# A change to a kernel

A Trainium2 kernel in raw Bass. Each change is traced through the code before it is run; then its result is given, and at the end why.

## The inputs

The reference program's inputs, by name, type and shape:

~~~text
L0_attn_x: float32 [1, 2048, 256]
L0_ffn_Wg: float32 [8, 256]
L0_ffn_W1: float32 [896, 256]
L0_ffn_W2: float32 [256, 896]
L0_ffn_W3: float32 [896, 256]
L0_ffn_A1: float32 [8, 32, 256]
L0_ffn_B1: float32 [8, 896, 32]
L0_ffn_A2: float32 [8, 32, 896]
L0_ffn_B2: float32 [8, 256, 32]
L0_ffn_A3: float32 [8, 32, 256]
L0_ffn_B3: float32 [8, 896, 32]
L1_attn_w_qkv: float32 [768, 256]
L1_attn_w_o: float32 [256, 256]
L1_ffn_gate_weight: float32 [32, 256]
L1_ffn_gate_up_proj: float32 [32, 192, 256]
L1_ffn_down_proj: float32 [32, 256, 96]
~~~

## The kernel

This version passes the check below. Parts that the changes do not touch are left out, as marked.

~~~python
from contextlib import ExitStack
import concourse.bass as bass
import concourse.bacc as bacc
from concourse import mybir
import numpy as np
F32, F32R, BF16, U32 = mybir.dt.float32, mybir.dt.float32r, mybir.dt.bfloat16, mybir.dt.uint32
ALU = mybir.AluOpType
ACT = mybir.ActivationFunctionType
AX_X = mybir.AxisListType.X
P = 128
T, H = 2048, 256
NT = T // P
NB, BLK = 4, 512
TPB = BLK // P
NC = H // P
F, FT = 896, 896 // P
E0, R0 = 8, 32
# ... lines 18 to 29 left out
PARTS = ((1, 0), (0, 1), (0, 0))
class Signal:
    def __init__(self, sem, events, by=1):
        self.sem, self.by = sem, by
        self.at = {e: n + 1 for n, e in enumerate(events)}
    def after(self, event):
        return self.sem, self.by * self.at[event]
# ... lines 37 to 43 left out
def build(nc, x_tm, x_fm, w13_d, a13_d, b13_d, w2a2_d, b2_d, wg0_d, wqkv_d, wo_d, wg1_d, wgu_d, wdn_d,
          ident_d, identb_d, trimax_d, triexp_d, iota_d, out_d):
    with ExitStack() as ctx:
        def sem(name):
            return ctx.enter_context(nc.semaphore(name))
        def sig(name, events, by=1):
            return Signal(sem(name), list(events), by)
        base = (nc.sbuf_base + 31) // 32 * 32
        cursor = [base]
        def at(name, shape, dt, offset=None):
            size = int(np.prod(shape[1:])) * (2 if dt == BF16 else 4)
            if offset is None:
                offset = cursor[0]
            cursor[0] = (offset + size + 31) // 32 * 32
            return nc.alloc_sbuf_tensor_at(name, list(shape), dt, offset=offset)
        x = at("x", [P, NT, H], F32)
        ident = at("ident", [P, P], F32)
        identb = at("identb", [P, P], BF16)
# ... lines 62 to 69 left out
        R = cursor[0]
        xtb = at("xtb", [P, 2, NC, BLK], F32R, R)
        w13 = at("w13", [P, 2, NC, 2, F], F32R)
        a13 = at("a13", [P, 2, NC, 2, E0 * R0], F32R)
        b13 = at("b13", [P, 2, NC, 2, F], F32R)
        w2a2 = at("w2a2", [P, 2, FT, 2 * H], F32R)
        b2 = at("b2", [P, 2, NC, H], F32R)
        wg0 = at("wg0", [P, NC, E0], F32)
        MA = cursor[0]
        ma = at("ma", [P, 2, 2, 2, NC, BLK], F32R)
        silu0 = at("silu0", [P, 2, BLK], F32)
# ... lines 81 to 101 stand in the diff
        att_t = at("att_t", [P, NC, H], F32)
        nmax_a = at("nmax_a", [P, NC], F32)
        sum_a = at("sum_a", [P, NC], F32)
        rec_a = at("rec_a", [P, NC], F32)
        w13_raw = at("w13_raw", [P, NC, 2, F], F32)
        a13_raw = at("a13_raw", [P, NC, 2, E0 * R0], F32)
        b13_raw = at("b13_raw", [P, NC, 2, F], F32)
        w2a2_raw = at("w2a2_raw", [P, FT, 2 * H], F32)
# ... lines 110 to 117 left out
        probs = at("probs", [P, 4, 2, BLK], F32)
        PR = cursor[0] - 4 * 2 * BLK * 4
        usum = at("usum", [P, BLK], F32)
# ... lines 121 to 163 left out
        ps = nc.alloc_psum_tensor("ps", [P, 8, 512], F32)
# ... lines 165 to 168 left out
        w0_in = {n: sem(f"w0_in_{n}") for n in ("w13", "a13", "b13", "w2a2", "b2")}
# ... lines 170 to 190 left out
        turned_hi = sig("turned_hi", turns)
        turned_lo = sig("turned_lo", turns)
        bb = range(NB)
# ... lines 194 to 208 stand in the diff
        jks = [(b, j, k) for b in bb for j in range(FT) for k in range(3)]
        x2_full = sig("x2_full", jks)
        x2_hi = sig("x2_hi", jks)
        x2_lo = sig("x2_lo", jks)
        down0 = sig("down0", [(b, j) for b in bb for j in range(FT)])
        bc2 = [(b, c) for b in bb for c in range(NC)]
        g_full = sig("g_full", bc2)
        g_hi = sig("g_hi", bc2)
        g_lo = sig("g_lo", bc2)
        out0 = sig("out0", bb)
        bt = [(b, t) for b in bb for t in range(TPB)]
        out0_read = sig("out0_read", bt)
# ... lines 221 to 223 left out
        bm = [(b, m) for b in bb for m in range(4)]
# ... lines 225 to 234 left out
        first_in = [sem(f"first_in{b}") for b in bb]
        stack_in = [sem(f"stack_in{i}") for i in range(2)]
        max_in = [sem(f"max_in{b}") for b in bb]
# ... lines 238 to 282 left out
        logits1 = sig("logits1", bb)
        lg1_shift = sig("lg1_shift", range(2))
        prob_exp = sig("prob_exp", range(2))
        ce_wide = sig("ce_wide", bb)
        ce_ps = sig("ce_ps", bb)
        ce_sb = sig("ce_sb", bb)
# ... lines 289 to 299 left out
        h_lo = sig("h_lo", hjt)
        down1 = sig("down1", hj)
        acc_read = sig("acc_read", [(hf, t) for hf in range(2) for t in range(8)])
# ... lines 303 to 309 stand in the diff
        def tail_turn(r):
            n = r - last_round
            return n // 5 if n >= 0 and n % 5 == 0 and n // 5 < NB - 1 else None
# ... lines 313 to 319 left out
        def _(sp_):
            for b in range(NB):
                sp_.dma_start(x[:, TPB * b:TPB * (b + 1), :], x_tm[:, TPB * b:TPB * (b + 1), :]).then_inc(x_in[b], 16)
            sp_.dma_start(ident[:, :], ident_d).then_inc(consts_in, 16)
            sp_.dma_start(identb[:, :], identb_d).then_inc(consts_in, 16)
# ... lines 325 to 328 left out
            for n, raw, src in (("w13", w13_raw, w13_d), ("a13", a13_raw, a13_d), ("b13", b13_raw, b13_d), ("w2a2", w2a2_raw, w2a2_d),
                                ("b2", b2_raw, b2_d)):
                sp_.dma_start(raw.ap(), src).then_inc(w0_in[n], 16)
            sp_.dma_start(wg0[:, :, :], wg0_d).then_inc(lora_in, 16)
            sp_.wait_ge(*out0_read.after((NB - 1, TPB - 1)))
# ... lines 334 to 381 left out
        def _(pool):
            steps_done = [0]
            def settle(ins):
                steps_done[0] += 1
                ins.then_inc(pool_step, 1)
                pool.wait_ge(pool_step, steps_done[0])
            pool.memset(half_neg[:, :], -0.5).then_inc(pool_const, 1)
            pool.wait_ge(pool_const, 1)
            def rstd(st, b):
                pool.wait_ge(*var_ready.after((st, b)))
                pool.tensor_tensor(ln_rstd[:, b % 2, :], ln_var[:, b % 2, :], half_neg[:, :], ALU.pow) \
                    .then_inc(rstd_ready.sem, 1)
            def max_rows(g, qb):
                n = round_no[g, qb]
                pool.wait_ge(*max_lo.after((g, qb)))
                for h in range(GH):
                    for part in range(2):
                        row = MROW + part
                        pool.dma_start(stack[row:row + 1, g % 2, 0, h, BLK * qb:BLK * (qb + 1)].bitcast(F32)
                                       .rearrange("a (t q) -> a t q", q=P),
                                       mrow[TPB * h:TPB * (h + 1), n % 2, part, :].bitcast(F32)) \
                            .then_inc(max_in[qb], 16)
# ... lines 404 to 410 stand in the diff
                pool.memset(row_fill[:, i, :].bitcast(F32), float(i)).then_inc(fill_ready, 1)
            for i in range(2):
                if i:
# ... lines 414 to 423 left out
            for b in range(NB):
                rstd("C", b)
            for hf in range(2):
                for j in range(JT):
                    n = hj_no(hf, j)
                    pool.wait_ge(*wd_hi.after((hf, j)))
                    settle(pool.tensor_tensor(gu[:, n % 3, 1, :, :, :].rearrange("p a b c -> p (a b c)"),
# ... lines 431 to 433 left out
                    pool.tensor_tensor(dn[:, n % 3, 1, :], dn_raw[:, n % 3, :], dn[:, n % 3, 0, :].bitcast(F32),
                                       ALU.subtract).then_inc(wd_lo.sem, 1)
                    if hf and j == 3:
                        for b in range(2):
                            rstd("D", b)
            for b in range(2, NB):
                rstd("D", b)
        @block.scalar
        def _(act):
            def copy(out, in_):
                return act.activation(out, in_, ACT.Copy)
# ... lines 445 to 448 left out
            def turn_hi(st, b, dst):
                for c in range(NC):
                    act.wait_ge(*turned.after((st, b, c)))
                    copy(dst[:, 0, c, :] if st == "B" else dst[:, 0, c, BLK * b:BLK * (b + 1)], ps[:, turn_bank(st, b, c), :]) \
                        .then_inc(turned_hi.sem, 1)
            for n, raw, part in (("w13", w13_raw, w13), ("a13", a13_raw, a13), ("b13", b13_raw, b13), ("w2a2", w2a2_raw, w2a2),
                                 ("b2", b2_raw, b2)):
                act.wait_ge(w0_in[n], 16)
                copy(part[:, 0], raw.ap()).then_inc(w0_hi.sem, 1)
# ... lines 458 to 471 stand in the diff
                act.activation(exp0[:, :], gap0[:, :], ACT.Exp).then_inc(gap_exp.sem, 1)
                widen(b, ("mask0", "mask1"))
# ... lines 474 to 501 stand in the diff
                turn_hi("C", b, xtc)
                for m in range(4):
                    n = 4 * b + m
# ... lines 505 to 507 left out
                    copy(qk_out[:, n % 2, 0, :], ps[:, m, :]).then_inc(qk_hi.sem, 1)
                for t in range(TPB * b, TPB * (b + 1)):
                    act.wait_ge(*v_ps.after(t))
                    act.wait_ge(v_ones, 1)
                    copy(vaug[:, 0:NT * HEADS * VW].rearrange("p (t h d) -> p t h d", t=NT, d=VW)[:, t, :, 0:HD],
                         ps[:, 4 + t % 2, 0:H].rearrange("p (h d) -> p h d", d=HD)).then_inc(v_ready.sem, 1)
            for s, (g, qb, kt) in enumerate(real):
                off = max(0, kt - TPB * qb) * P
                for p in range(2):
# ... lines 517 to 519 left out
                    act.activation(probs[:, (2 * s + p) % 4, :, off:BLK], ps[:, 2 * p:2 * p + 2, off:BLK], ACT.Exp,
                                   scale=float(HD) ** -0.5).then_inc(exp_done.sem, 1)
                if (g, qb, kt) == (NG - 1, NB - 2, 0):
                    act.wait_ge(wo_in, 16)
                    copy(wo[:, 0, :, :], wo_raw[:, :, :]).then_inc(wo_hi, 1)
                    act.wait_ge(wg1_in, 16)
                    copy(wg1[:, 0, :, :], wg1_raw[:, :, :]).then_inc(wg1_hi, 1)
# ... lines 527 to 529 left out
            def weights_hi(hf, j):
# ... lines 531 to 536 left out
                copy(dn[:, n % 3, 0, :], dn_raw[:, n % 3, :]).then_inc(wd_hi.sem, 1)
            def wide_weights(hf):
                for b in range(2 * hf, 2 * hf + 2):
                    act.wait_ge(*ce_ps.after(b))
                    copy(ce_bc[:, BLK * b:BLK * (b + 1)], ps[:, b % 2, :]).then_inc(ce_sb.sem, 1)
# ... lines 542 to 550 left out
            for i, (hf, j, tb) in enumerate(hjt):
# ... lines 552 to 561 left out
                copy(hpart[:, n % 2, tb, 0, :], hfull[:, tb, :]).then_inc(h_hi.sem, 1)
# ... lines 563 to 565 left out
        def _(dve):
            done = [0]
            def step(ins):
                done[0] += 1
                ins.then_inc(dve_step, 1)
            def settle():
                dve.wait_ge(dve_step, done[0])
            def low(out, full, hi):
                return dve.tensor_tensor(out, full, hi.bitcast(F32), ALU.subtract)
            def layer_norm(st, b, n_prior=None):
# ... lines 576 to 583 left out
                dve.tensor_scalar(ln_var[:, q, :], ln_mv[:, q, :, 1], EPS, None, ALU.add).then_inc(var_ready.sem, 1)
# ... lines 585 to 605 left out
            for b in range(NB):
                for t in range(TPB * b, TPB * (b + 1)):
                    dve.wait_ge(*mix_ready.after(t))
                    dve.tensor_tensor(x[:, t, :], ps[:, 4 + t % 4, 0:H], x[:, t, :], ALU.add).then_inc(mix_read.sem, 1)
                dve.wait_ge(*mix_read.after(TPB * (b + 1) - 1))
                layer_norm("A", b)
                if b == 0:
                    for n, raw, part in (("w13", w13_raw, w13), ("a13", a13_raw, a13), ("b13", b13_raw, b13), ("w2a2", w2a2_raw, w2a2),
                                         ("b2", b2_raw, b2)):
                        dve.wait_ge(*w0_hi.after(n))
                        low(part[:, 1], raw.ap(), part[:, 0]).then_inc(w0_ready.sem, 1)
            def turn_lo(st, b, dst):
                for c in range(NC):
                    dve.wait_ge(*turned_hi.after((st, b, c)))
                    if st == "B":
                        out, hi = dst[:, 1, c, :], dst[:, 0, c, :]
                    else:
                        out, hi = (dst[:, i, c, BLK * b:BLK * (b + 1)] for i in (1, 0))
                    low(out, ps[:, turn_bank(st, b, c), :], hi).then_inc(turned_lo.sem, 1)
            def masks(b):
                dve.wait_ge(*logits0.after(b))
                step(dve.tensor_copy(lg0[:, :, :].rearrange("p t e -> p (t e)"), ps[:, 0, 0:TPB * E0]))
                settle()
                for t in range(TPB):
                    step(dve.max(top0[:, t, :], lg0[:, t, :]))
                settle()
                for t in range(TPB):
                    step(dve.max_index(idx0[:, t, :], top0[:, t, :], lg0[:, t, :]))
                dve.tensor_tensor(gap0[:, :], top0[:, :, 1], top0[:, :, 0], ALU.subtract).then_inc(gap_ready.sem, 1)
                settle()
                step(dve.tensor_copy(idx0f[:, :, :], idx0[:, :, 0:2]))
                settle()
                for k in range(2):
                    step(dve.tensor_tensor(mask0[:, k, :, :], iota[:, None, 0:E0].broadcast_to([P, TPB, E0]),
                                           idx0f[:, :, k:k + 1].broadcast_to([P, TPB, E0]), ALU.is_equal))
                settle()
                step(dve.tensor_tensor(mdiff[:, :, :], mask0[:, 1, :, :], mask0[:, 0, :, :], ALU.subtract))
# ... lines 643 to 650 stand in the diff
                step(dve.tensor_scalar(den0[:, :], exp0[:, :], 1.0, None, ALU.add))
                settle()
                step(dve.reciprocal(rw0[:, 0, :], den0[:, :]))
                settle()
# ... lines 655 to 677 stand in the diff
                    dve.tensor_tensor(x2f[:, c, :], x2u[:, 0, :], x2u[:, 1, :], ALU.add).then_inc(g_full.sem, 1)
# ... lines 679 to 685 stand in the diff
                    xt = x[:, TPB * b + t, :]
                    dve.tensor_tensor(xt, ps[:, 6 + t // 2, H * (t % 2):H * (t % 2 + 1)], xt, ALU.add) \
                        .then_inc(out0_read.sem, 1)
            turn_lo("B", 0, xtb)
            for b in range(NB):
                masks(b)
# ... lines 692 to 716 stand in the diff
                        dve.wait_ge(*silu_ready.after((b, j, k)))
# ... lines 718 to 724 stand in the diff
                            dve.wait_ge(*x2_hi.after((b, j, 0)))
                            low(x2[:, slot, 1, 0, :], x2f[:, 0, :], x2[:, slot, 0, 0, :]).then_inc(x2_lo.sem, 1)
# ... lines 727 to 734 stand in the diff
                    dve.wait_ge(*x2_hi.after((b, j, 1)))
# ... lines 736 to 749 stand in the diff
            layer_norm("B", NB - 1)
            dve.wait_ge(*ln_ready.after(("B", NB - 1)))
            dve.memset(vaug[:, :], 1.0).then_inc(v_ones, 1)
            dve.wait_ge(wqkv_hi, 1)
            low(wqkv[:, 1, :, :], wqkv_raw[:, :, :], wqkv[:, 0, :, :]).then_inc(wqkv_ready, 1)
            for b in range(NB):
                turn_lo("C", b, xtc)
                for m in range(4):
                    n = 4 * b + m
                    dve.wait_ge(*qk_hi.after((b, m)))
                    low(qk_out[:, n % 2, 1, :], ps[:, m, :], qk_out[:, n % 2, 0, :]).then_inc(qk_lo.sem, 1)
            def turned_max(g, qb):
# ... lines 762 to 768 left out
                low(mrow[:, n % 2, 1, :], ps[0:GH * TPB, 7, 0:P], mrow[:, n % 2, 0, :]).then_inc(max_lo.sem, 1)
# ... lines 770 to 778 left out
            def attention_residual(t):
                dve.wait_ge(*proj_ps.after(t))
                dve.tensor_tensor(x[:, t, :], ps[:, proj_bank(t), 0:H], x[:, t, :], ALU.add).then_inc(proj_read.sem, 1)
# ... lines 782 to 784 left out
            for s in range(n_steps):
# ... lines 786 to 813 left out
                if 0 <= r < len(real):
                    if real[r] == (NG - 1, NB - 2, 0):
                        dve.wait_ge(wo_hi, 1)
                        low(wo[:, 1, :, :], wo_raw[:, :, :], wo[:, 0, :, :]).then_inc(wo_ready, 1)
                        dve.wait_ge(wg1_hi, 1)
                        low(wg1[:, 1, :, :], wg1_raw[:, :, :], wg1[:, 0, :, :]).then_inc(wg1_ready, 1)
# ... lines 820 to 937 left out
        def _(pe):
            def product(out, pairs, first=True, last=True, **more):
                n, todo = 0, len(pairs) * len(PARTS)
                for lhs, rhs in pairs:
                    for i, k in PARTS:
                        n += 1
                        mm = pe.matmul(out, lhs(i), rhs(k), start=first and n == 1, stop=last and n == todo, **more)
                return mm
            def turn(st, b, src):
                for c in range(NC):
                    for t in range(TPB):
                        mm = pe.transpose(ps[:, turn_bank(st, b, c), P * t:P * (t + 1)], src[:, TPB * b + t, P * c:P * (c + 1)],
                                          ident[:, :])
                    mm.then_inc(turned.sem, 1)
            for t in range(NT):
                if t % TPB == 0:
                    pe.wait_ge(x_in[t // TPB], 16)
                for c in range(NC):
                    mm = pe.matmul(ps[:, c, 0:H], x[:, t, P * c:P * (c + 1)], x[:, t, :], start=t == 0, stop=t == NT - 1)
                    if t == NT - 1:
                        mm.then_inc(energy_ready.sem, 1)
            pe.wait_ge(consts_in, 80)
            for j in range(NC):
                for c in range(NC):
                    if j == 0:
                        pe.wait_ge(*att_norm.after(c))
                    mm = pe.transpose(ps[:, 2 + j, P * c:P * (c + 1)], attn[:, c, P * j:P * (j + 1)], ident[:, :])
                mm.then_inc(att_tps.sem, 1)
            pe.wait_ge(xfm_in, 16)
            pe.wait_ge(*att_tsb.after(NC - 1))
            for t in range(NT):
                if t >= 4:
                    pe.wait_ge(*mix_read.after(t - 4))
                for j in range(NC):
                    mm = pe.matmul(ps[:, 4 + t % 4, 0:H], xt_in[:, j, P * t:P * (t + 1)], att_t[:, j, :],
                                   start=j == 0, stop=j == NC - 1)
                mm.then_inc(mix_ready.sem, 1)
            pe.wait_ge(lora_in, 16)
            def logits(b):
                for c in range(NC):
                    pe.wait_ge(*turned_lo.after(("B", b, c)))
                for t in range(TPB):
                    n = 0
                    for c in range(NC):
                        for i in (1, 0):
                            mm = pe.matmul(ps[:, 0, E0 * t:E0 * (t + 1)],
                                           xtb[:, i, c, P * t:P * (t + 1)].bitcast(F32), wg0[:, c, :],
                                           start=n == 0, stop=n == 3)
                            n += 1
                mm.then_inc(logits0.sem, 1)
# ... lines 988 to 996 stand in the diff
                    product(ps[:, w, :],
                            [(lambda i, c=c: w13[:, i, c, w, P * j:P * (j + 1)], lambda k, c=c: xtb[:, k, c, :])
                             for c in range(NC)], True, False, skip_group_check=True)
# ... lines 1000 to 1006 stand in the diff
                                 False, True, skip_group_check=True)
                mm.then_inc(mlp_ps.sem, 1)
# ... lines 1009 to 1017 stand in the diff
                for t in range(TPB):
                    mm = product(ps[:, 6 + t // 2, H * (t % 2):H * (t % 2 + 1)],
                                 [(lambda i: x2[:, slot, i, 2, P * t:P * (t + 1)], lambda q: w2a2[:, q, j, 0:H])],
                                 j == 0 and t % 2 == 0, False, skip_group_check=True)
                mm.then_inc(down0.sem, 1)
            def lora_out(b):
                for c in range(NC):
# ... lines 1025 to 1031 stand in the diff
            turn("B", 0, x)
            logits(0)
            for b in range(NB):
                widen(b, ("mask0", "mask1"))
                pe.wait_ge(*wide_sb.after((b, "mask1")))
                if b == 0:
                    pe.wait_ge(*w0_ready.after("w13"))
# ... lines 1039 to 1045 stand in the diff
                    pe.wait_ge(*w0_ready.after("a13"))
                for w in range(2):
                    for c in range(NC):
# ... lines 1049 to 1055 stand in the diff
                        pe.wait_ge(*x2_full.after((b, j - 1, 1)))
# ... lines 1057 to 1086 stand in the diff
                pe.wait_ge(*ln_ready.after(("B", b)))
                if b:
                    for c in range(NC):
# ... lines 1090 to 1092 left out
                for m in range(4):
                    if b:
                        pe.wait_ge(*qk_lo.after((b - 1, m)))
                    product(ps[:, m, :],
                            [(lambda i, c=c: wqkv[:, i, c, P * m:P * (m + 1)],
                              lambda k, c=c: xtc[:, k, c, BLK * b:BLK * (b + 1)]) for c in range(NC)]) \
                        .then_inc(qk_ps.sem, 1)
                for t in range(TPB * b, TPB * (b + 1)):
                    if t >= 2:
                        pe.wait_ge(*v_ready.after(t - 2))
                    product(ps[:, 4 + t % 2, 0:H],
# ... lines 1104 to 1108 left out
            def score_units(s, first, last):
                for u in units_at[s][first:last] if s < len(units_at) else []:
# ... lines 1111 to 1121 left out
                    mm = pe.matmul(ps[:, 4 + n % 2, 0:width], stack[:, g % 2, 0, h, P * qt:P * (qt + 1)],
                                   stack[:, g % 2, 1, h, BLK * kb:BLK * kb + width], start=True, stop=not last)
                    if last:
                        mm = pe.matmul(ps[:, 4 + n % 2, width - P:width], identb[:, :], trimax[:, :],
                                       start=False, stop=True)
                    mm.then_inc(scored.sem, 1)
            def values(r):
# ... lines 1129 to 1134 left out
                for h in range(GH):
                    v0 = (kt * HEADS + GH * g + h) * VW
                    mm = pe.matmul(ps[32 * h:32 * (h + 1), 6, off:BLK], vaug[:, v0:v0 + 32],
                                   probs[:, (2 * r + h // 2) % 4, h % 2, off:BLK],
                                   start=kt == 0, stop=kt == TPB * (qb + 1) - 1, skip_group_check=True)
                mm.then_inc(pv_done.sem, 1)
# ... lines 1141 to 1155 left out
            for s in range(n_steps):
# ... lines 1157 to 1163 left out
                for p in range(2):
                    score_units(s, p, p + 1)
                    if 0 <= r < len(real):
                        if r:
                            pe.wait_ge(*exp_done.after((r - 1, p)))
                        for h in (2 * p, 2 * p + 1):
                            mm = pe.matmul(ps[:, h, off:BLK], stack[:, g % 2, 1, h, P * kt:P * (kt + 1)],
                                           stack[:, g % 2, 0, h, BLK * qb + off:BLK * (qb + 1)],
                                           start=True, stop=not diag)
                            if diag:
                                mm = pe.matmul(ps[:, h, off:off + P], identb[:, :], triexp[:, :],
                                               start=False, stop=True)
                        mm.then_inc(st_ready.sem, 1)
# ... lines 1177 to 1180 left out
                if s in max_at:
# ... lines 1182 to 1184 left out
                    pe.transpose(ps[0:GH * TPB, 7, 0:P], nmx[:, n % 2, :], ident[:, :]).then_inc(max_turned.sem, 1)
                if s in out_at:
                    pe.wait_ge(*u_copied.after(out_at[s]))
                    misc_free(pe, ("out", out_at[s]))
                    for t in range(TPB):
                        mm = pe.transpose(ps[:, 7, P * t:P * (t + 1)], usum[:, P * t:P * (t + 1)], ident[:, :])
                    mm.then_inc(u_turned.sem, 1)
# ... lines 1192 to 1206 left out
            def logits1_of(b):
                pe.wait_ge(*turned_lo.after(("D", b, NC - 1)))
                for t in range(TPB * b, TPB * (b + 1)):
                    at_ = E1 * (t % PAIR)
                    mm = product(ps[:, 7 - b // 2, at_:at_ + E1],
                                 [(lambda i, c=c: xtd[:, i, c, P * t:P * (t + 1)], lambda k, c=c: wg1[:, k, c, :])
                                  for c in range(NC)])
                mm.then_inc(logits1.sem, 1)
# ... lines 1215 to 1226 left out
            def widen_weights(hf):
                for b in range(2 * hf, 2 * hf + 2):
                    pe.wait_ge(*ce_wide.after(b))
                    for t in range(TPB):
                        mm = pe.transpose(ps[:, b % 2, P * t:P * (t + 1)], cex[:, b % 2, t, :], ident[:, :])
                    mm.then_inc(ce_ps.sem, 1)
            def down(hf, j):
# ... lines 1234 to 1238 left out
                for a in range(PAIR):
                    tb, t = a // 4, a % 4
                    mm = product(ps[:, a // 2, H * (a % 2):H * (a % 2 + 1)],
                                 [(lambda i: hpart[:, n % 2, tb, i, P * t:P * (t + 1)], lambda k: dn[:, n % 3, k, :])],
                                 j == 0 and a % 2 == 0, j == JT - 1, skip_group_check=True)
                mm.then_inc(down1.sem, 1)
            pe.wait_ge(*turned_lo.after(("D", NB - 1, NC - 1)))
            pe.wait_ge(*lg1_shift.after(1))
            for hf in range(2):
                for j in range(JT):
                    n = hj_no(hf, j)
                    pe.wait_ge(*wd_lo.after((hf, j)))
                    for tb in range(2):
# ... lines 1252 to 1254 left out
                        for w in range(2):
                            mm = product(ps[:, 4 + 2 * tb + w, :],
                                         [(lambda i, c=c: gu[:, n % 3, i, c, w, :],
                                           lambda k, c=c: xtd[:, k, c, col:col + BLK]) for c in range(NC)])
                        mm.then_inc(gu_ps.sem, 1)
# ... lines 1260 to 1266 left out
def kernel(**inputs):
# ... lines 1268 to 1276 left out
    B = [a["L0_ffn_B1"], a["L0_ffn_B3"]]
# ... lines 1278 to 1306 left out
~~~

## The check

Each version is built for the chip and then run in the instruction-level simulator with its race detector on. The run must end, and the outputs must be finite and agree with the reference within bounds. A version can fail by a data race, a semaphore race, a deadlock, NaN or inf, wrong values, a read of memory that it has not written, or a refusal by the build. The simulator fills memory that was never written with NaN and refuses most reads of bytes that still belong to an earlier tile.

## Change 1, to the kernel above

~~~diff
--- before.py
+++ after.py
@@ -81,21 +81,21 @@
         x2f = at("x2f", [P, 2, BLK], F32)
         x2u = at("x2u", [P, 2, BLK], F32)
         bc = at("bc", [P, 4, BLK], F32)
-        mx = at("mx", [P, 4, TPB, P], F32)
+        bc_mask = at("bc_mask", [P, 2, BLK], BF16)
+        mx = at("mx", [P, 2, TPB, P], F32)
+        mx_mask = at("mx_mask", [P, 2, TPB, P], BF16)
         lg0 = at("lg0", [P, TPB, E0], F32)
         top0 = at("top0", [P, TPB, 8], F32)
         idx0 = at("idx0", [P, TPB, 8], U32)
         idx0f = at("idx0f", [P, TPB, 2], F32)
         mask0 = at("mask0", [P, 2, TPB, E0], F32)
         mdiff = at("mdiff", [P, TPB, E0], F32)
-        mw0 = at("mw0", [P, 2, TPB, E0], F32)
         gap0 = at("gap0", [P, TPB], F32)
         exp0 = at("exp0", [P, TPB], F32)
         den0 = at("den0", [P, TPB], F32)
         rw0 = at("rw0", [P, 2, TPB], F32)
         x2 = at("x2", [P, 2, 2, 3, BLK], F32R)
         B_END = cursor[0]
-        g_part = at("g_part", [P, 2, NC, BLK], F32R, MA)
         xt_in = at("xt_in", [P, NC, T], F32, MA)
         att = at("att", [P, NC, H], F32)
         attn = at("attn", [P, NC, H], F32)
@@ -194,15 +194,17 @@
         logits0 = sig("logits0", bb)
         gap_ready = sig("gap_ready", bb)
         gap_exp = sig("gap_exp", bb)
-        wides = [(b, i) for b in bb for i in ("mask0", "mask1", "rw0", "rw1", "mw0", "mw1")]
+        wides = [(b, i) for b in bb for i in ("mask0", "mask1", "rw0", "rw1")]
         wide = sig("wide", wides)
         wide_ps = sig("wide_ps", wides)
         wide_sb = sig("wide_sb", wides)
         a_ps = sig("a_ps", [(b, w, c) for b in bb for w in range(2) for c in range(NC)])
-        bkwc = [(b, k, w, c) for b in bb for k in range(2) for w in range(2) for c in range(NC)]
-        ma_full = sig("ma_full", bkwc)
-        ma_hi = sig("ma_hi", bkwc)
-        ma_lo = sig("ma_lo", bkwc)
+        bwc = [(b, w, c) for b in bb for w in range(2) for c in range(NC)]
+        ma_full = sig("ma_full", [i + (k,) for i in bwc for k in range(2)])
+        ma_hi = sig("ma_hi", [i + (k,) for i in bwc for k in range(2)])
+        ma_lo = [sig(f"ma_lo{k}", bwc) for k in range(2)]
+        mw_ready = sig("mw_ready", bb)
+        rows2_done = sig("rows2_done", bb)
         jk = [(b, j, k) for b in bb for j in range(FT) for k in range(2)]
         mlp_ps = sig("mlp_ps", jk)
         silu_ready = sig("silu_ready", jk)
@@ -303,7 +305,10 @@
         stored = sem("stored")
         def hj_no(hf, j):
             return hf * JT + j
-        wide_place = {"mask0": (0, 0), "mask1": (1, 1), "rw0": (2, 2), "rw1": (3, 3), "mw0": (0, 4), "mw1": (1, 5)}
+        wide_place = {"mask0": (mx_mask[:, 0], identb, 0, bc_mask[:, 0, :]), "mask1": (mx_mask[:, 1], identb, 1, bc_mask[:, 1, :]),
+                      "rw0": (mx[:, 0], ident, 2, bc[:, 2, :]), "rw1": (mx[:, 1], ident, 3, bc[:, 3, :])}
+        def g_part(b, part, c):
+            return x2[:, (b + 1) * FT % 2, part, c, :]
         def turn_bank(st, b, c):
             return {"B": 0, "C": 6, "O": 4, "D": 2 + 2 * (b % 2)}[st] + c
         last_round = real.index((NG - 1, NB - 1, 0))
@@ -404,7 +409,20 @@
             for b in range(NB):
                 rstd("A", b)
             for b in range(NB):
-                rstd("B", b)
+                for i, (w, c) in enumerate([(w, c) for w in range(2) for c in range(NC)]):
+                    pool.wait_ge(*ma_hi.after((b, w, c, 1)))
+                    pool.tensor_tensor(ma[:, 1, w, 1, c, :], x2u[:, i % 2, :], ma[:, 0, w, 1, c, :].bitcast(F32),
+                                       ALU.subtract).then_inc(ma_lo[1].sem, 1)
+                pool.wait_ge(*wide_sb.after((b, "rw1")))
+                pool.wait_ge(*ma_lo[1].after((b, 1, NC - 1)))
+                if b:
+                    pool.wait_ge(*g_full.after((b - 1, NC - 1)))
+                settle(pool.tensor_tensor(bc[:, 0, :], bc_mask[:, 0, :], bc[:, 2, :], ALU.mult))
+                settle(pool.tensor_tensor(bc[:, 1, :], bc_mask[:, 0, :], bc_mask[:, 1, :], ALU.add))
+                pool.tensor_tensor(bc[:, 1, :], bc[:, 1, :], bc[:, 3, :], ALU.mult).then_inc(mw_ready.sem, 1)
+                if b:
+                    rstd("B", b - 1)
+            rstd("B", NB - 1)
             pool.wait_ge(*out0_read.after((NB - 1, TPB - 1)))
             pool.wait_ge(*rstd_ready.after(("B", NB - 1)))
             for i in range(2):
@@ -458,14 +476,12 @@
             def widen(b, names):
                 for i in names:
                     act.wait_ge(*wide_ps.after((b, i)))
-                    slot, bank = wide_place[i]
+                    _, _, bank, place = wide_place[i]
                     if b and i in ("rw0", "rw1"):
                         act.wait_ge(*x2_full.after((b - 1, FT - 1, 2)))
-                    elif b and i in ("mask0", "mask1"):
-                        act.wait_ge(*g_full.after((b - 1, NC - 1)))
-                    elif i in ("mw0", "mw1"):
-                        act.wait_ge(*ma_full.after((b, 1, 1, NC - 1)))
-                    copy(bc[:, slot, :], ps[:, bank, :]).then_inc(wide_sb.sem, 1)
+                    elif b:
+                        act.wait_ge(*mw_ready.after(b - 1))
+                    copy(place, ps[:, bank, :]).then_inc(wide_sb.sem, 1)
             turn_hi("B", 0, xtb)
             for b in range(NB):
                 act.wait_ge(*gap_ready.after(b))
@@ -474,28 +490,30 @@
                 if b:
                     for c in range(NC):
                         act.wait_ge(*g_full.after((b - 1, c)))
-                        copy(g_part[:, 0, c, :], x2f[:, c, :]).then_inc(g_hi.sem, 1)
-                for i, (k, w, c) in enumerate([(k, w, c) for k in range(2) for w in range(2) for c in range(NC)]):
-                    act.wait_ge(*ma_full.after((b, k, w, c)))
-                    copy(ma[:, 0, w, k, c, :], x2f[:, i % 2, :]).then_inc(ma_hi.sem, 1)
-                widen(b, ("rw0", "rw1", "mw0", "mw1"))
+                        copy(g_part(b - 1, 0, c), x2f[:, c, :]).then_inc(g_hi.sem, 1)
+                for i, (w, c) in enumerate([(w, c) for w in range(2) for c in range(NC)]):
+                    for k, full in enumerate((x2f, x2u)):
+                        act.wait_ge(*ma_full.after((b, w, c, k)))
+                        copy(ma[:, 0, w, k, c, :], full[:, i % 2, :]).then_inc(ma_hi.sem, 1)
                 for j in range(FT):
                     if j >= 2:
                         act.wait_ge(*down0.after((b, j - 2)))
                     elif b:
-                        act.wait_ge(*down0.after((b - 1, FT - 1)))
+                        act.wait_ge(*out0.after(b - 1))
                     for k in range(2):
                         act.wait_ge(*mlp_ps.after((b, j, k)))
                         act.activation(silu0[:, k, :], ps[:, 0, :], ACT.Silu).then_inc(silu_ready.sem, 1)
                         act.wait_ge(*x2_full.after((b, j, k)))
                         copy(x2[:, (b * FT + j) % 2, 0, k, :], x2f[:, k, :]).then_inc(x2_hi.sem, 1)
+                        if (j, k) == (0, 0):
+                            widen(b, ("rw0", "rw1"))
+                    if j == FT - 1 and b < NB - 1:
+                        turn_hi("B", b + 1, xtb)
                     act.wait_ge(*x2_full.after((b, j, 2)))
                     copy(x2[:, (b * FT + j) % 2, 0, 2, :], x2u[:, 0, :]).then_inc(x2_hi.sem, 1)
-                if b < NB - 1:
-                    turn_hi("B", b + 1, xtb)
             for c in range(NC):
                 act.wait_ge(*g_full.after((NB - 1, c)))
-                copy(g_part[:, 0, c, :], x2f[:, c, :]).then_inc(g_hi.sem, 1)
+                copy(g_part(NB - 1, 0, c), x2f[:, c, :]).then_inc(g_hi.sem, 1)
             act.wait_ge(wqkv_in, 16)
             copy(wqkv[:, 0, :, :], wqkv_raw[:, :, :]).then_inc(wqkv_hi, 1)
             for b in range(NB):
@@ -643,8 +661,8 @@
                 settle()
                 for k, src in ((0, mask0[:, 0, :, :]), (1, mdiff[:, :, :])):
                     if b:
-                        dve.wait_ge(*wide_ps.after((b - 1, f"mw{k}")))
-                    dve.tensor_copy(mx[:, k, :, :].rearrange("p t (r e) -> p t r e", e=E0),
+                        dve.wait_ge(*wide_ps.after((b - 1, f"mask{k}")))
+                    dve.tensor_copy(mx_mask[:, k, :, :].rearrange("p t (r e) -> p t r e", e=E0),
                                     src[:, :, None, :].broadcast_to([P, TPB, P // E0, E0])).then_inc(wide.sem, 1)
             def weights(b):
                 dve.wait_ge(*gap_exp.after(b))
@@ -655,23 +673,16 @@
                 step(dve.tensor_tensor(rw0[:, 1, :], exp0[:, :], rw0[:, 0, :], ALU.mult))
                 settle()
                 for k in range(2):
-                    step(dve.tensor_tensor(mw0[:, k, :, :], mask0[:, k, :, :],
-                                           rw0[:, k, :, None].broadcast_to([P, TPB, E0]), ALU.mult))
-                settle()
-                for k in range(2):
                     if b:
                         dve.wait_ge(*wide_ps.after((b - 1, f"rw{k}")))
-                    dve.tensor_copy(mx[:, 2 + k, :, :], rw0[:, k, :, None].broadcast_to([P, TPB, P])) \
+                    dve.tensor_copy(mx[:, k, :, :], rw0[:, k, :, None].broadcast_to([P, TPB, P])) \
                         .then_inc(wide.sem, 1)
-                for k in range(2):
-                    dve.wait_ge(*wide_ps.after((b, f"mask{k}")))
-                    dve.tensor_copy(mx[:, k, :, :].rearrange("p t (r e) -> p t r e", e=E0),
-                                    mw0[:, k, :, None, :].broadcast_to([P, TPB, P // E0, E0])).then_inc(wide.sem, 1)
             def lora_sum(b):
-                dve.wait_ge(*down0.after((b, FT - 1)))
+                dve.wait_ge(*rows2_done.after(b))
+                dve.wait_ge(*mw_ready.after(b))
+                dve.wait_ge(*x2_hi.after((b, FT - 1, 2)))
                 for c in range(NC):
                     for k in range(2):
-                        dve.wait_ge(*wide_sb.after((b, f"mw{k}")))
                         step(dve.tensor_tensor(x2u[:, k, :], ps[:, 2 + 2 * k + c, :], bc[:, k, :], ALU.mult))
                     settle()
                     dve.wait_ge(*x2_hi.after((b, FT - 1, c)))
@@ -679,7 +690,7 @@
                     dve.wait_ge(*g_full.after((b, c)))
                 for c in range(NC):
                     dve.wait_ge(*g_hi.after((b, c)))
-                    low(g_part[:, 1, c, :], x2f[:, c, :], g_part[:, 0, c, :]).then_inc(g_lo.sem, 1)
+                    low(g_part(b, 1, c), x2f[:, c, :], g_part(b, 0, c)).then_inc(g_lo.sem, 1)
             def residual(b):
                 dve.wait_ge(*out0.after(b))
                 for t in range(TPB):
@@ -692,25 +703,18 @@
                 if b:
                     lora_sum(b - 1)
                 weights(b)
-                if b:
-                    residual(b - 1)
-                todo = [(k, w, c) for k in range(2) for w in range(2) for c in range(NC)]
-                def ma_low(i):
-                    k, w, c = todo[i]
-                    dve.wait_ge(*ma_hi.after((b, k, w, c)))
-                    low(ma[:, 1, w, k, c, :], x2f[:, i % 2, :], ma[:, 0, w, k, c, :]).then_inc(ma_lo.sem, 1)
-                for i, (k, w, c) in enumerate(todo):
-                    dve.wait_ge(*wide_sb.after((b, f"mask{k}")))
+                for i, (w, c) in enumerate([(w, c) for w in range(2) for c in range(NC)]):
                     dve.wait_ge(*a_ps.after((b, w, c)))
-                    if i >= 2:
-                        ma_low(i - 2)
-                        dve.wait_ge(*ma_lo.after((b,) + todo[i - 2]))
-                    elif b:
-                        dve.wait_ge(*g_lo.after((b - 1, NC - 1)))
-                    dve.tensor_tensor(x2f[:, i % 2, :], ps[:, 2 + 2 * w + c, :], bc[:, k, :], ALU.mult) \
-                        .then_inc(ma_full.sem, 1)
-                ma_low(6)
-                ma_low(7)
+                    for k, full in enumerate((x2f, x2u)):
+                        dve.wait_ge(*wide_sb.after((b, f"mask{k}")))
+                        if i >= 2 and k:
+                            dve.wait_ge(*ma_lo[1].after((b, (i - 2) // NC, (i - 2) % NC)))
+                        elif b and i < 2:
+                            dve.wait_ge(*g_lo.after((b - 1, NC - 1)))
+                        dve.tensor_tensor(full[:, i % 2, :], ps[:, 2 + 2 * w + c, :], bc_mask[:, k, :], ALU.mult) \
+                            .then_inc(ma_full.sem, 1)
+                    dve.wait_ge(*ma_hi.after((b, w, c, 0)))
+                    low(ma[:, 1, w, 0, c, :], x2f[:, i % 2, :], ma[:, 0, w, 0, c, :]).then_inc(ma_lo[0].sem, 1)
                 for j in range(FT):
                     slot = (b * FT + j) % 2
                     for k in range(2):
@@ -718,7 +722,7 @@
                         if j:
                             dve.wait_ge(*x2_lo.after((b, j - 1, k)))
                         else:
-                            dve.wait_ge(*ma_lo.after((b, 1, 1, NC - 1)))
+                            dve.wait_ge(*ma_lo[0].after((b, 1, NC - 1)))
                         dve.tensor_tensor(x2f[:, k, :], ps[:, 1, :], silu0[:, k, :], ALU.mult) \
                             .then_inc(x2_full.sem, 1)
                         if k == 0:
@@ -727,8 +731,8 @@
                     dve.wait_ge(*x2_full.after((b, j, 1)))
                     if j:
                         dve.wait_ge(*x2_lo.after((b, j - 1, 2)))
-                    elif b:
-                        dve.wait_ge(*g_full.after((b - 1, NC - 1)))
+                    else:
+                        dve.wait_ge(*ma_lo[1].after((b, 1, NC - 1)))
                     for k in range(2):
                         dve.wait_ge(*wide_sb.after((b, f"rw{k}")))
                         step(dve.tensor_tensor(x2u[:, k, :], x2f[:, k, :], bc[:, 2 + k, :], ALU.mult))
@@ -736,14 +740,16 @@
                     low(x2[:, slot, 1, 1, :], x2f[:, 1, :], x2[:, slot, 0, 1, :]).then_inc(x2_lo.sem, 1)
                     settle()
                     dve.tensor_tensor(x2u[:, 0, :], x2u[:, 0, :], x2u[:, 1, :], ALU.add).then_inc(x2_full.sem, 1)
+                    if j == FT - 1 and b < NB - 1:
+                        turn_lo("B", b + 1, xtb)
                     dve.wait_ge(*x2_hi.after((b, j, 2)))
                     low(x2[:, slot, 1, 2, :], x2u[:, 0, :], x2[:, slot, 0, 2, :]).then_inc(x2_lo.sem, 1)
+                    if j == 0 and b:
+                        residual(b - 1)
                     if j == 1 and b:
                         dve.wait_ge(*out0_read.after((b - 1, TPB - 1)))
                         layer_norm("B", b - 1)
                 dve.wait_ge(*x2_lo.after((b, FT - 1, 2)))
-                if b < NB - 1:
-                    turn_lo("B", b + 1, xtb)
             lora_sum(NB - 1)
             residual(NB - 1)
             dve.wait_ge(*out0_read.after((NB - 1, TPB - 1)))
@@ -988,9 +994,9 @@
             def widen(b, names):
                 for i in names:
                     pe.wait_ge(*wide.after((b, i)))
-                    slot, bank = wide_place[i]
+                    src, unit, bank, _ = wide_place[i]
                     for t in range(TPB):
-                        mm = pe.transpose(ps[:, bank, P * t:P * (t + 1)], mx[:, slot, t, :], ident[:, :])
+                        mm = pe.matmul(ps[:, bank, P * t:P * (t + 1)], src[:, t, :], unit[:, :], start=True, stop=True)
                     mm.then_inc(wide_ps.sem, 1)
             def hidden(j):
                 for w in range(2):
@@ -1000,7 +1006,7 @@
             def lora(b, j, k):
                 for w in range(2):
                     if j == 0:
-                        pe.wait_ge(*ma_lo.after((b, k, w, NC - 1)))
+                        pe.wait_ge(*ma_lo[k].after((b, w, NC - 1)))
                     mm = product(ps[:, w, :],
                                  [(lambda i, c=c: b13[:, i, c, w, P * j:P * (j + 1)],
                                    lambda q, c=c: ma[:, q, w, k, c, :]) for c in range(NC)],
@@ -1009,9 +1015,10 @@
             def down_lora(b, j, k, c):
                 slot = (b * FT + j) % 2
                 pe.wait_ge(*x2_lo.after((b, j, k)))
-                product(ps[:, 2 + 2 * k + c, :],
+                mm = product(ps[:, 2 + 2 * k + c, :],
                         [(lambda i: w2a2[:, i, j, H + P * c:H + P * (c + 1)], lambda q: x2[:, slot, q, k, :])],
                         j == 0, j == FT - 1, skip_group_check=True)
+                return mm
             def down_sum(b, j):
                 slot = (b * FT + j) % 2
                 pe.wait_ge(*x2_lo.after((b, j, 2)))
@@ -1025,7 +1032,7 @@
                     pe.wait_ge(*g_lo.after((b, c)))
                 for t in range(TPB):
                     mm = product(ps[:, 6 + t // 2, H * (t % 2):H * (t % 2 + 1)],
-                                 [(lambda i, c=c: g_part[:, i, c, P * t:P * (t + 1)], lambda q, c=c: b2[:, q, c, :])
+                                 [(lambda i, c=c: g_part(b, i, c)[:, P * t:P * (t + 1)], lambda q, c=c: b2[:, q, c, :])
                                   for c in range(NC)], False, True, skip_group_check=True)
                 mm.then_inc(out0.sem, 1)
             pe.wait_ge(*ln_ready.after(("A", 0)))
@@ -1039,7 +1046,6 @@
                 hidden(0)
                 if b:
                     pe.wait_ge(*g_full.after((b - 1, NC - 1)))
-                    lora_out(b - 1)
                 else:
                     pe.wait_ge(*mix_read.after(NT - 1))
                 if b == 0:
@@ -1049,7 +1055,9 @@
                         product(ps[:, 2 + 2 * w + c, :],
                                 [(lambda q, i=i: a13[:, q, i, w, P * c:P * (c + 1)], lambda q, i=i: xtb[:, q, i, :])
                                  for i in range(NC)]).then_inc(a_ps.sem, 1)
-                if b == 0:
+                if b:
+                    lora_out(b - 1)
+                else:
                     pe.wait_ge(*w0_ready.after("b2"))
                 for j in range(FT):
                     if j:
@@ -1057,30 +1065,32 @@
                         hidden(j)
                     lora(b, j, 0)
                     if j == 0:
-                        pe.wait_ge(*ma_full.after((b, 1, 1, NC - 1)))
-                        widen(b, ("rw0", "rw1", "mw0", "mw1"))
-                        if b:
-                            pe.wait_ge(*out0_read.after((b - 1, TPB - 1)))
+                        pe.wait_ge(*ma_full.after((b, 1, NC - 1, 1)))
+                        widen(b, ("rw0", "rw1"))
                     else:
                         if j == 1:
-                            pe.wait_ge(*wide_sb.after((b, "mw1")))
+                            pe.wait_ge(*wide_sb.after((b, "rw1")))
                         for k, c in ((0, 0), (0, 1), (1, 0)):
                             down_lora(b, j - 1, k, c)
                     pe.wait_ge(*x2_full.after((b, j, 0)))
                     lora(b, j, 1)
                     if j:
                         down_lora(b, j - 1, 1, 1)
+                        if j == 1 and b:
+                            pe.wait_ge(*out0_read.after((b - 1, TPB - 1)))
                         down_sum(b, j - 1)
                 pe.wait_ge(*x2_full.after((b, FT - 1, 1)))
                 if b < NB - 1:
                     pe.wait_ge(*ln_ready.after(("A", b + 1)))
                     turn("B", b + 1, x)
-                for k in range(2):
-                    for c in range(NC):
-                        down_lora(b, FT - 1, k, c)
-                down_sum(b, FT - 1)
+                for c in range(NC):
+                    down_lora(b, FT - 1, 0, c)
                 if b < NB - 1:
                     logits(b + 1)
+                for c in range(NC):
+                    mm = down_lora(b, FT - 1, 1, c)
+                mm.then_inc(rows2_done.sem, 1)
+                down_sum(b, FT - 1)
             lora_out(NB - 1)
             pe.wait_ge(wqkv_ready, 1)
             for b in range(NB):
~~~

### Trace

1. The hunks in order.
 - Allocations: `bc_mask` and `mx_mask` (BF16) are added, `mx` is halved, `mw0` and the `g_part` tensor are removed.
 - Signals: `mw0`/`mw1` leave `wides`; `ma_full`/`ma_hi` are reordered to (b,w,c,k); `ma_lo` is split in two; `mw_ready` and `rows2_done` are new.
 - `wide_place` now holds source, unit, bank and place; `g_part(b, part, c)` becomes a view of `x2`.
 - Pool: takes the k=1 low halves of `ma`, forms `bc[:, 0]` and `bc[:, 1]`, then runs `rstd("B", b-1)`.
 - Scalar: new waits in `widen`, new `ma` order, `out0` wait before `x2`, `rw` widening inside j=0, `turn_hi` inside j=6.
 - Vector: mask copies, `weights`, `lora_sum`, the `ma` loop, `turn_lo` and `residual` move.
 - Tensor: widening by matmul (banks 0 to 3), `lora_out` after the a13 products, `logits` between the last `down_lora` pairs.

2. Space. Before, `bc` 8 KiB plus `mx` 8 KiB; after, 8+2+4+2 KiB. `lg0` keeps its offset; `x2` moves down 256 bytes with `mw0` gone. `xt_in` is pinned at `MA`, so the raw buffers do not move. They still overlap this region. `low(part[:, 1], raw.ap(), ...)` waits `w0_hi` and runs on Vector before `turn_lo("B", 0, xtb)`; `masks(0)` opens with a wait on `logits0`, which Tensor posts after waiting `turned_lo`, so Scalar's raw reads and Vector's own are finished before Vector's writes. Pool and Scalar reach the region only through later Vector signals.

3. Is widening legal and numerically right? `pe.matmul(..., src[:, t, :], unit[:, :], start=True, stop=True)` gives `src.T @ I`, with bf16/bf16 for masks and fp32/fp32 for `rw`. Output is fp32, 512 columns, one bank. Four starts in one bank clear bits only, and none of the four accumulates. Masks are 0 or 1 and `mdiff` is -1, 0 or 1: exact in BF16. `identb` is covered by `consts_in`, 80.

4. What do the `bc` products mean? `bc_mask[:, 1]` holds mask1 − mask0. Pool computes `bc[:, 0] = mask0*rw0`, then `bc[:, 1] = mask0 + mdiff = mask1`, then multiplies by `bc[:, 3]` = rw1. `settle` separates the writes from the reads. These equal the old mw0 and mw1. All operands are SBUF, which GpSimd requires. `ma` on Pool is F32R output with `.bitcast(F32)` input, like the existing `dn` subtraction.

5. `ma` loop by hand, block 0.
 - i=0: `x2f[0]`, `x2u[0]` written, `ma_full` 1 and 2. Scalar makes `ma_hi` 1 and 2. Vector waits 1 and takes the k=0 low half; Pool waits 2 and takes k=1.
 - i=2: `x2u[0]` is rewritten after `ma_lo[1].after((0, 0, 0))`, which follows Scalar's read and is Pool's read.
 - `x2f[0]` at i=2 has no `ma_lo[0]` wait; is the low read at i=0 finished? At i=1 Vector waits `ma_hi.after((0, 0, 1, 0))`. That follows `ma_full` of an instruction issued behind that low. The Trainium skill's Vector page says the next operation does not start until the pipe empties, and calls the queue strict FIFO. So the later signal implies the earlier completion.
 - i=3 is alike. Counts per block: 8 `ma_hi`, 4 on each `ma_lo`.
 - For b=1, i<2 waits `g_lo.after((0, 1))`, after `g_full`, freeing both scratch pairs.

6. Can `ma` be overwritten while block b−1 still reads it? Every write follows `ma_full(b)`, hence `a_ps(b)`, which the Tensor queue issues after `lora(b-1, 6, 1)`. The skill's tensor page says matmuls complete in program order. `lora(b, 0, k)` waits `ma_lo[k]` for each w, and each low half follows its `ma_hi`.

7. Does `g_part` in `x2` collide? `FT`=7. For b=0 the slot is 7%2=1; block 0 uses slot 1 at j=5 and slot 0 at j=6. Tensor's reads of j=5 (`down_lora`, `down_sum(0, 5)`) precede `rows2_done(0)`, and Scalar writes only after `g_full(0, c)`, which follows `rows2_done`. Block 1, j=0 uses slot 7%2=1 too: Scalar waits `out0.after(0)`, set by the last `lora_out` matmul. At j=1 (slot 0) the same wait covers `down_sum(0, 6)`, issued earlier. Vector's low halves wait `x2_hi`. Block 3 uses slot 28%2=0, last used at j=5 (26%2=0). No overlap remains.

8. Rewrites of `bc_mask` and `bc`. Mask widening for b≥1 waits `mw_ready.after(b - 1)`: Pool's reads are over, and Pool had waited `ma_lo[1].after((b, 1, NC - 1))`, which follows every Vector mask product. `rw` slots wait `x2_full(b-1, 6, 2)`, with `mw_ready` already passed. Pool rewrites `bc[:, 0:2]` after `g_full.after((b - 1, NC - 1))`. `lora_sum` waits `mw_ready(b)` and `x2_hi(b, 6, 2)` before overwriting `x2u`.

9. PSUM.
 - `rw` goes to banks 2 and 3 after `ma_full.after((b, 1, NC - 1, 1))`, the last `a_ps` read; Tensor reuses them after `wide_sb` of `rw1`.
 - `lora_sum` reads banks 2 to 5 after `rows2_done`; the last matmul of `down_lora(b, 6, 1, 1)` carries it through the new `return mm`. The next a13 products wait `g_full`.
 - Banks 6 and 7: `lora_out` accumulates with no start between it and `down_sum(b-1, 6)`; `down_sum(b, 0)` waits `out0_read`, moved to j=1.
 - Banks 0 and 1: `turn` follows `x2_full(b, 6, 1)`; `logits(b + 1)` waits both `turned_lo`.

10. Could the reordering hang?
 - Block end, b=0: Tensor turns after `x2_full(0, 6, 1)`; Scalar's `turn_hi` precedes `x2_hi(0, 6, 2)`; Vector's `turn_lo` precedes its wait on that event. Tensor's k=0 lows are already posted, `logits(1)` then needs only `turned_lo`, and k=1 lows are posted before `turn_lo`. `down_sum` follows.
 - Block 1 start: `masks(1)` posts `wide`; Scalar widens, needing `mw_ready(0)`, independent of block 1. `lora_sum(0)` gives `g_full`, Scalar `g_hi`, Vector `g_lo`. Tensor issues a13, then `lora_out(0)`. Scalar's `out0(0)` wait follows its four `ma_hi` pairs, so a13 does not depend on it.
 - j=0: `lora(1, 0, 0)` posts `mlp_ps`; Tensor widens `rw` before waiting `x2_full(1, 0, 0)`; Scalar widens after `x2_hi(1, 0, 0)`. Vector's `rw` products come later.
 - `residual(0)` follows j=0; Tensor's `out0_read` wait is in j=1. `layer_norm("B", 0)` at j=1 needs `rstd`, which Pool reaches after `wide_sb(1, "rw1")`, a j=0 event. Its hidden lines are not judged.

11. Copies of `mx_mask` and `mx` wait `wide_ps` of block b−1 under the right names. `wide` order mask0, mask1, rw0, rw1 matches all three engines. `xtb` is rewritten by `turn_hi` after `turned`, which follows `hidden(6)` on the Tensor queue.

12. No fault was found. The riskiest access is `g_part` living in `x2`; `act.wait_ge(*out0.after(b - 1))` closes its reuse, and `rows2_done` its first write. The `x2f` reuse without its own wait rests on Vector's ordered completion. The forecast is a pass, with the left-out norm and overlay lines as the remaining doubt.

Verdict before the run: it passes the check (chance of passing: 86 in 100).

### Result

The version passed the check.

## Why change 1 passed

A near version failed with a data race:

~~~text
RaceCondition: Single-core race (core 0)
WRITE(ma_67) without proper synchronization with prior op READ(g_part_86) which is PE instruction #621, but this WRITE is only synchronized with PE instructions through #602.
Prior Instruction I-7633 :  PE Matmult wait:S[g_lo]>=2 out=[dt.float32@ps_set+3072:[[4096, 128], [1, 256]]] in=[dt.float32r@b2_65_set:[[1024, 128], [1, 256]], dt.float32r@g_part_86_set+1024:[[2048, 128], [1, 128]]] start_tensor_calc=False stop_tensor_calc=False tile_size=(128, 128) tile_position=(0, 0) 
[cut]
~~~

From that version to this one (the hunks that bear on the fault; 2 others are left out):

~~~diff
--- before.py
+++ after.py
@@ -97,5 +97,4 @@
         x2 = at("x2", [P, 2, 2, 3, BLK], F32R)
         B_END = cursor[0]
-        g_part = at("g_part", [P, 2, NC, BLK], F32R, MA)
         xt_in = at("xt_in", [P, NC, T], F32, MA)
         att = at("att", [P, NC, H], F32)
@@ -309,4 +308,6 @@
         wide_place = {"mask0": (mx_mask[:, 0], identb, 0, bc_mask[:, 0, :]), "mask1": (mx_mask[:, 1], identb, 1, bc_mask[:, 1, :]),
                       "rw0": (mx[:, 0], ident, 2, bc[:, 2, :]), "rw1": (mx[:, 1], ident, 3, bc[:, 3, :])}
+        def g_part(b, part, c):
+            return x2[:, (b + 1) * FT % 2, part, c, :]
         def turn_bank(st, b, c):
             return {"B": 0, "C": 6, "O": 4, "D": 2 + 2 * (b % 2)}[st] + c
@@ -490,5 +491,5 @@
                     for c in range(NC):
                         act.wait_ge(*g_full.after((b - 1, c)))
-                        copy(g_part[:, 0, c, :], x2f[:, c, :]).then_inc(g_hi.sem, 1)
+                        copy(g_part(b - 1, 0, c), x2f[:, c, :]).then_inc(g_hi.sem, 1)
                 for i, (w, c) in enumerate([(w, c) for w in range(2) for c in range(NC)]):
                     for k, full in enumerate((x2f, x2u)):
@@ -499,5 +500,5 @@
                         act.wait_ge(*down0.after((b, j - 2)))
                     elif b:
-                        act.wait_ge(*down0.after((b - 1, FT - 1)))
+                        act.wait_ge(*out0.after(b - 1))
                     for k in range(2):
                         act.wait_ge(*mlp_ps.after((b, j, k)))
@@ -1032,5 +1033,5 @@
                 for t in range(TPB):
                     mm = product(ps[:, 6 + t // 2, H * (t % 2):H * (t % 2 + 1)],
-                                 [(lambda i, c=c: g_part[:, i, c, P * t:P * (t + 1)], lambda q, c=c: b2[:, q, c, :])
+                                 [(lambda i, c=c: g_part(b, i, c)[:, P * t:P * (t + 1)], lambda q, c=c: b2[:, q, c, :])
                                   for c in range(NC)], False, True, skip_group_check=True)
                 mm.then_inc(out0.sem, 1)
~~~

The pass holds because the split of block b−1's LoRA sum, `g_part`, no longer shares bytes with `ma`. The change moves `lora_out(b - 1)` behind the a13 products. Those products post `a_ps`, which releases `ma_full` and then the writes of `ma`. So the `ma` chain of block b proves nothing about the later reads of `g_part`.

The near version kept `g_part` at offset `MA`. Its message says this: the write of `ma_67` is ordered against PE only through #602, while the read of `g_part_86` is #621. The writer's engine is not printed; likely it is Scalar's `copy(ma[:, 0, w, k, c, :], ...)`. The kernel before the change used the same overlay safely, because `lora_out(b - 1)` was issued before the products that increment `a_ps`, and PE matmuls complete in program order (skill page).

Here `g_part(b, ...)` is slot `(b + 1) * FT % 2` of `x2`. Its first write follows `g_full`, hence `rows2_done`, hence PE's reads of j=5. Its reuse at j=0 of the next block waits `act.wait_ge(*out0.after(b - 1))`; the near version's `down0` event there precedes `lora_out`. The deciding rule, that a write must be ordered after every earlier read of the bytes, comes from the message.

The trace in hindsight. The forecast was right. Step 7 decided it: block 0 puts `g_part` in slot 7%2=1, last read by PE at j=5, and block 3 in slot 28%2=0, last read at index 26; `rows2_done` and `out0` order both ends. Step 6 gives the matching chain for `ma`, though it never says that the old overlay at `MA` would break once `lora_out` moved. Step 5 misquotes its source: the skill's Vector page adds that a next operation that is not held starts earlier, and strict FIFO stands on the tensor and PSUM pages, not there. Step 10 leaves hidden norm lines unjudged, and step 12 names them and the overlay lines as doubt; the simulator's pass settles these for its own check. Step 5's reuse of `x2f` also passed there; the chip was not run.

To carry over. When a reader is moved behind the instruction whose semaphore releases another buffer, check whether the two buffers share bytes; if they do, the old chain no longer orders the read before the overwrite.
